# A change to a kernel

A Trainium2 kernel in raw Bass. Each change is traced through the code before it is run; then its result is given, and at the end why.

## The inputs

From the reference program:

~~~python
kernel_name = 'mk_gnn_preln_d2_gnn_r8_32d1f5'
~~~

The reference program's inputs, by name, type and shape:

~~~text
x: float32 [12500, 128]
src: int32 [200000]
dst: int32 [200000]
edge_type_4: int32 [200000]
edge_weight: float32 [200000]
L0_gnn_W1: float32 [4, 128, 128]
L0_gnn_root1: float32 [128, 128]
L0_gnn_b1: float32 [128]
L0_gnn_W2: float32 [4, 128, 128]
L0_gnn_root2: float32 [128, 128]
L0_gnn_b2: float32 [128]
L1_gnn_W: float32 [128, 128]
L1_gnn_b: float32 [128]
~~~

## The kernel

This version passes the check below. Parts that the changes do not touch are left out, as marked.

~~~python
import concourse.bass as bass
from concourse import mybir
from contextlib import ExitStack
P = 128
CG = 4
UG = 4
UC = CG * UG
RING = 4
# ... lines 9 to 14 stand in the diff
    fp32, bf16, i32 = mybir.dt.float32, mybir.dt.bfloat16, mybir.dt.int32
    ALU, ACT, AX = mybir.AluOpType, mybir.ActivationFunctionType, mybir.AxisListType.X
    REDUCE_MAX = bass.bass_isa.ReduceOp.max
    N, D = x.shape
    E = src.shape[0]
    R = W1.shape[0]
    RD = R * D
    NT = -(-N // P)
    last_rows = N - (NT - 1) * P
    ACC = max(NT * P, N + W)
    C = -(-E // P)
    tail_edges = E - (C - 1) * P
    NG = -(-C // CG)
    NU = -(-NG // UG)
    NI = -(-NU // RING)
    last_units = NU - (NI - 1) * RING
    last_chunks = C - (NU - 1) * UC
# ... lines 32 to 46 stand in the diff
        def sb(name, shape, dt=fp32):
            return ctx.enter_context(nc.sbuf_tensor(name, shape, dt))
        def sem(name):
            return ctx.enter_context(nc.semaphore(name))
        acc = sb("acc", [P, ACC])
        src_col, code_col = sb("src_col", [P, C], i32), sb("code_col", [P, C], i32)
        key_col, rel, key0 = sb("key_col", [P, C]), sb("rel", [P, C]), sb("key0", [P, C])
        type_col = sb("type_col", [P, C], bf16)
        w_col, sw_col = sb("w_col", [P, C]), sb("sw_col", [P, C])
        base_f = sb("base_f", [P, NG])
        base_i = sb("base_i", [1, NG], i32)
        first_node = sb("first_node", [P, NU * UG])
        idx = sb("idx", [P, NSLOT], i32)
        rows = sb("rows", [P, NSLOT, D])
        win = sb("win", [P, WIN])
        wide = win[:, 0:2 * UC * RW].rearrange("p (a c w) -> p a c w", a=2, w=RW)
        window = win[:, 0:NSLOT * W].rearrange("p (s w) -> p s w", w=W)
        gwindow = win[:, 0:RD]
# ... lines 65 to 71 stand in the diff
        gagg = st[:, 0, :]
        first_f = st[:, 1, 0:P]
        W1s, W2s = sb("W1s", [P, R, D]), sb("W2s", [P, R, D])
        W3s, W3T = sb("W3s", [P, D]), sb("W3T", [P, D])
        root1s, root2s = sb("root1s", [P, D]), sb("root2s", [P, D])
        b1s, b2s = sb("b1s", [P, 1]), sb("b2s", [P, 1])
        b3z, b3row = sb("b3z", [P, D]), sb("b3row", [P, D])
        ident = sb("ident", [P, P])
        zeros = sb("zeros", [P, P])
# ... lines 81 to 89 stand in the diff
        small = sb("small", [1, 4])
        flag = sb("flag", [1, 1], i32)
        gtmp = sb("gtmp", [P, 6])
        bank = [ctx.enter_context(nc.psum_tensor(f"bank{k}", [P, 512], fp32)) for k in range(8)]
        list_ps, first_ps, base_ps, w3_ps, ext_ps, extg_ps = bank[4:8], bank[3], bank[4], bank[5], bank[6], bank[7]
        half_ps, mix_ps, wide_ps, own0_ps, turn_ps = bank[0:4], bank[4], bank[5], bank[6], bank[7]
        own_ps = turn_ps[:, P:2 * P]
        agg_ps, fin_ps = bank[0:4], bank[4:6]
        s_first, s_first_f, s_first_t = sem("s_first"), sem("s_first_f"), sem("s_first_t")
        s_list = [sem(f"s_list{k}") for k in range(4)]
        s_weights = sem("s_weights")
        s_const, s_const_d = sem("s_const"), sem("s_const_d")
        s_cast_a, s_cast_d = sem("s_cast_a"), sem("s_cast_d")
        s_turned = sem("s_turned")
        s_copied_d, s_copied_a = sem("s_copied_d"), sem("s_copied_a")
        s_base, s_base_c = sem("s_base"), sem("s_base_c")
        s_ext, s_ext_t, s_ext_b, s_extg = sem("s_ext"), sem("s_ext_t"), sem("s_ext_b"), sem("s_extg")
        s_flag = sem("s_flag")
        s_w3, s_w3c = sem("s_w3"), sem("s_w3c")
        s_clear = sem("s_clear")
        s_step = sem("s_step")
        s_hold = sem("s_hold")
# ... lines 112 to 124 stand in the diff
            sem(n) for n in ("s_gs", "s_gwindow", "s_gagg", "s_gagg_sb", "s_gmix", "s_gacc"))
        def wait(eng, s, v):
            if isinstance(v, int) and v <= 0:
                return
            eng.wait_ge(s, v)
        def hold(eng):
            eng.sem_inc(s_hold)
        def first(b, n):
            return isinstance(b, int) and b < n
        def units(eng, unit, whole=True):
            def body(i, n):
                for v in range(n):
                    unit(i, v)
            if whole:
                body(0, RING)
            with eng.Fori(1, NI - 2) as i:
                body(i, RING)
            body(NI - 2, RING)
            body(NI - 1, last_units)
# ... lines 144 to 149 left out
        def fours(eng, tile):
            for v in range(XR):
                tile(v, v, 0)
            with eng.Fori(1, NT // XR) as i:
                for v in range(XR):
                    tile(i * XR + v, v, i)
            for v in range(NT % XR):
                tile(NT // XR * XR + v, v, NT // XR)
        def groups_of(u):
            return range(UG) if not isinstance(u, int) else range(min(UG, NG - u * UG))
        def chunks_of(u):
            return UC if not isinstance(u, int) else min(UC, C - u * UC)
        def group_chunks(u, q):
            return CG if not isinstance(u, int) else min(CG, C - (u * UG + q) * CG)
        def columns(t, n=1):
            return acc[:, bass.ds(t * P, n * P)]
        def row_base(r, slot):
            v, k = divmod(slot, UC)
            last = v < last_units - 1 or (v == last_units - 1 and k < last_chunks)
# ... lines 169 to 184 stand in the diff
            weights = ((W1s[:, :, :], W1.rearrange("r f o -> f r o")), (root1s[:, :], root1),
                       (b1s[:, :], b1.rearrange("(p a) -> p a", a=1)), (W3s[:, :], W3),
                       (b3z[0:1, :], b3.rearrange("(p a) -> p a", p=1)),
                       (W2s[:, :, :], W2.rearrange("r f o -> f r o")), (root2s[:, :], root2),
                       (b2s[:, :], b2.rearrange("(p a) -> p a", a=1)))
# ... lines 190 to 201 stand in the diff
                    tile1_out(i * XR + v, v, True)
            for t in range(whole * XR, NT):
                tile1_out(t, t % XR, t < NT - XR)
            def tile2_out(t, s, i):
                eng.wait_ge(s_fin_a, t + (NT + 1))
                eng.dma_start(table2[bass.ds(t * P, P), :], st[:, s, 0:D]).then_inc(s_stored[s], 16)
                eng.wait_ge(s_fin_d, t + 1)
                eng.dma_start(x2[bass.ds(t * P, P), :], st[:, s, D:2 * D]).then_inc(s_stored[s], 16)
            tiles(eng, tile2_out)
            def load_x2(t, s):
                eng.dma_start(x_rows[:, s, :], x2[bass.ds(t * P, P), :]).then_inc(s_load[s], 16)
# ... lines 213 to 216 left out
            def tile_out(t, s, more):
                eng.wait_ge(s_fin_d, t + (NT + 1))
                n = last_rows if isinstance(t, int) and t == NT - 1 else P
                eng.dma_start(out[bass.ds(t * P, n), :], st[0:n, s, 0:D]).then_inc(s_stored[s], 16)
# ... lines 221 to 225 left out
            for t in range(NT - 2, NT):
# ... lines 227 to 233 stand in the diff
            eng.affine_select(out=ident[:, :], in_=ident[:, :], compare_op=ALU.not_equal, fill=1.0,
                              base=0, pattern=[[-1, P]], channel_multiplier=1).then_inc(s_const, 1)
            eng.iota(iota[:, :], [[1, RD]], base=0, channel_multiplier=0,
# ... lines 237 to 269 stand in the diff
            with eng.Else():
                for k in range(NSLOT):
                    eng.wait_ge(s_row[k], 16)
# ... lines 273 to 279 stand in the diff
                eng.dma_start(to[:, 0:full].rearrange("p (t e) -> p t e", e=P),
# ... lines 281 to 285 left out
                              arr[(C - 1) * P:E].rearrange("(p e) -> p e", p=1)).then_inc(s_list[a], 16)
                if tail_edges < P:
                    eng.dma_start(to[rest:rest + 1, full + tail_edges:full + P],
                                  arr[E - (P - tail_edges):E].rearrange("(p e) -> p e", p=1)).then_inc(s_list[a], 16)
            for a in (0, 2):
                eng.wait_ge(s_list[a], 16 * LIST_LOADS)
                eng.activation(lists[a][:, 0:full], lists[a][:, 0:full].bitcast(i32), ACT.Copy)
                part = lists[a][0:C - full, full:full + P]
                eng.activation(part, part.bitcast(i32), ACT.Copy).then_inc(s_cast_a, 1)
            def copy_lists(a):
                for t in range(MB):
# ... lines 297 to 299 left out
                    eng.activation((type_col if a == 0 else w_col)[:, t * 512:t * 512 + w], list_ps[n % 4][:, 0:w],
# ... lines 301 to 316 stand in the diff
                eng.activation(hT[:, s, :], turn_ps[:, 0:P], ACT.Copy).then_inc(s_hT, 1)
            def prep(r, t, s):
                wait(eng, s_fin, t + (r * NT - 1))
                hold(eng)
                if r == 0:
                    eng.activation(tile_T[:, s, :], columns(t), ACT.Relu, bias=b1s[:, 0:1]).then_inc(s_prep, 1)
                else:
                    eng.activation(tile_T[:, s, :], columns(t), ACT.Copy).then_inc(s_prep, 1)
            def finish0(t, s, n):
# ... lines 326 to 329 left out
                hold(eng)
                eng.activation(columns(t), own_ps, ACT.Identity, bias=b2s[:, 0:1]).then_inc(s_own_sb, 1)
            def finish1(t, s, n, events):
                root_of_var(t + events, s, 1)
                eng.wait_ge(s_shift, t + (events + 1))
                eng.wait_ge(s_stored[s], n * 32 + stored_by(1, 0))
                normalise(st[:, s, 0:D], fin_ps[s][:, 0:D], s, 0).then_inc(s_fin_a, 1)
            def first_round():
# ... lines 338 to 341 left out
                                   half_ps[v % 2 * 2 + h][:, 0:w * RW], ACT.Copy).then_inc(s_sums, 1)
# ... lines 343 to 352 stand in the diff
                            sums_out(u - 1, v - 1, q, 2)
# ... lines 354 to 365 stand in the diff
                            eng.wait_ge(s_own0_add, u - 1)
                            prep(0, u - 2, v % 2)
                units(eng, unit)
                sums_out(NU - 1, NU - 1, 0, 2)
                sums_out(NU - 1, NU - 1, 1, NG - (NU - 1) * UG - 2)
                finish0(NT - 3, (NT - 3) % 2, (NT - 3) // 2)
                eng.wait_ge(s_acc, NG)
# ... lines 373 to 377 left out
            def fast(r):
# ... lines 379 to 385 stand in the diff
                units(eng, unit)
# ... lines 387 to 399 stand in the diff
                            eng.activation(gagg, agg_ps[0][:, :], ACT.Copy).then_inc(s_gagg_sb, 1)
                eng.wait_ge(s_gacc, (r + 1) * C * NT)
# ... lines 402 to 417 stand in the diff
                fast(1)
                fast(2)
# ... lines 420 to 426 stand in the diff
            eng.transpose(first_ps[:, 0:P], first_f, ident[:, :]).then_inc(s_first_t, 1)
# ... lines 428 to 431 left out
            for n in range(4 * MB):
# ... lines 433 to 437 left out
                for t in range(4 * t4, min(4 * t4 + 4, CT)):
                    k = min(P, C - t * P)
                    ins = eng.transpose(list_ps[n % 4][:, (t % 4) * P:(t % 4) * P + k], lists[a][0:k, t * P:(t + 1) * P],
                                        ident[0:k, 0:k])
                ins.then_inc(s_turned, 1)
            eng.wait_ge(s_const_d, N_CONST_D)
            eng.wait_ge(*copied(4 * MB - 4))
            eng.wait_ge(s_copied_d, 2 * MB)
            eng.matmul(base_ps[:, 0:NG], row0[:, :], key_col[:, 0:C:CG], start=True, stop=True).then_inc(s_base, 1)
            eng.wait_ge(*copied(4 * MB - 3))
            eng.wait_ge(s_weights, 16 * N_WEIGHTS)
            eng.transpose(w3_ps[:, 0:P], W3s[:, :], ident[:, :])
            eng.matmul(w3_ps[:, P:P + D], row0[:, :], b3z[:, :], start=True, stop=True).then_inc(s_w3, 1)
            eng.wait_ge(s_copied_a, 2 * MB)
            eng.wait_ge(s_ext, 1)
            eng.transpose(ext_ps[0:5, 0:P], ext[:, :], ident[:, :]).then_inc(s_ext_t, 1)
            eng.wait_ge(s_ext_b, 1)
            eng.matmul(extg_ps[:, 0:5], extb[:, :], ident[0:5, 0:5], start=True, stop=True).then_inc(s_ext_t, 1)
            eng.wait_ge(s_base_c, 1)
            eng.wait_ge(s_w3c, 1)
            eng.wait_ge(s_flag, 1)
            narrow = eng.value_load(flag[0:1, 0:1], min_val=0, max_val=1)
            def mix(rhs, w):
# ... lines 461 to 469 stand in the diff
                eng.matmul(own0_ps[:, 0:P], root1s[:, :], hT[:, s, :], start=True, stop=True).then_inc(s_own0, 1)
            def finish0(t, s, x_slot):
# ... lines 472 to 477 left out
                eng.matmul(own_ps, x_rows[:, x_slot, :], ident[:, :], start=False, stop=True).then_inc(s_own, 1)
            def finish(r, t, s):
                eng.wait_ge(s_prep, t + (r * NT + 1))
                if r == 1 and first(t, 2):
                    eng.wait_ge(s_fin_a, NT)
                    eng.wait_ge(s_acc, NG)
                elif r == 1:
                    eng.wait_ge(s_fin_a, t + (NT - 1))
                elif first(t, 2):
                    eng.wait_ge(s_fin_a, 2 * NT)
                wait(eng, s_fin_d, t + ((r - 1) * NT - 1))
                if r == 1:
                    eng.transpose(fin_ps[s][:, 0:D], tile_T[:, s, :], ident[:, :]).then_inc(s_fin, 1)
                else:
                    eng.matmul(fin_ps[s][:, 0:D], tile_T[:, s, :], W3T[:, :], start=True, stop=True).then_inc(s_fin, 1)
            def first_round():
                def mix_unit(u, v, w):
                    eng.wait_ge(s_sums, u * 2 + 2)
                    wait(eng, s_acc, u * UG)
                    mix(lambda k: sums[:, v % 2, 0:w, k * W:(k + 1) * W], w * W).then_inc(s_mix, 1)
                def unit(i, v):
                    u = i * RING + v
                    for q in range(UG):
                        h = q // 2
                        if q in groups_of(u):
                            n = group_chunks(u, q)
                            g = u * UG + q
# ... lines 505 to 518 stand in the diff
                    if not first(u, 2):
                        finish0(u - 2, v % 2, (v - 2) % XR)
                units(eng, unit)
                mix_unit(NU - 1, NU - 1, NG - (NU - 1) * UG)
                for t in range(NT - 2, NT):
                    finish0(t, t % 2, t % XR)
            def fast(r):
                def unit(i, v):
                    u = i * RING + v
                    eng.wait_ge(s_window, u + ((r - 1) * NU + 1))
                    if not first(u, RING) or r > 1:
                        eng.wait_ge(s_acc, u * UG + (r * NG - (RING - 1) * UG) if not first(u, RING) else r * NG)
                    for q in groups_of(u):
                        n = group_chunks(u, q)
                        for k in range(n):
                            slot = v * UC + q * CG + k
                            eng.wait_ge(s_row[slot], i * 16 + (row_base(r, slot) + 16))
                            ins = eng.matmul(agg_ps[v][:, q * W:(q + 1) * W], rows[:, slot, :], window[:, slot, :],
                                             start=(k == 0), stop=(k == n - 1))
                    ins.then_inc(s_agg, 1)
                    if not first(u, 2):
# ... lines 540 to 542 left out
                units(eng, unit)
                for t in range(NT - 2, NT):
# ... lines 545 to 554 stand in the diff
                        eng.wait_ge(s_gwindow, event)
                        if r == 0:
                            eng.matmul(agg_ps[0][:, :], rows[:, 0, :], gwindow, start=True, stop=True).then_inc(s_gagg, 1)
                            eng.wait_ge(s_gagg_sb, event)
                            mix(lambda k: gagg[:, k * P:(k + 1) * P], P).then_inc(s_gmix, 1)
                        else:
# ... lines 561 to 568 stand in the diff
                        finish(r, t, v)
                eng.wait_ge(s_gacc, (r + 1) * C * NT)
                (fours if r == 0 else tiles)(eng, tile)
            with eng.If(narrow == 1):
                first_round()
                fast(1)
                fast(2)
# ... lines 576 to 582 stand in the diff
                steps[0] += 1
                ins.then_inc(s_step, 1)
# ... lines 585 to 589 left out
            eng.memset(eps[:, :], LN_EPS).then_inc(s_const_d, 1)
            eng.memset(zeros[:, :], 0.0).then_inc(s_const_d, 1)
            eng.memset(row0[0:1, :], 1.0).then_inc(s_const_d, 1)
# ... lines 593 to 598 stand in the diff
            eng.tensor_copy(part, part.bitcast(i32)).then_inc(s_cast_d, 1)
            for t in range(MB):
                w = min(512, C - t * 512)
                lo = t * 512
                eng.wait_ge(s_turned, MB + t + 1)
                eng.wait_ge(s_copied_a, t + 1)
                eng.tensor_copy(src_col[:, lo:lo + w], list_ps[(MB + t) % 4][:, 0:w])
                eng.scalar_tensor_tensor(out=code_col[:, lo:lo + w], in0=list_ps[(MB + t) % 4][:, 0:w], scalar=float(R),
                                         in1=type_col[:, lo:lo + w], op0=ALU.mult, op1=ALU.add).then_inc(s_copied_d, 1)
# ... lines 608 to 616 left out
            eng.tensor_copy(base_i[0:1, :], base_ps[0:1, 0:NG])
            link(eng.tensor_copy(base_f[:, :], base_ps[:, 0:NG]))
            eng.sem_inc(s_base_c)
            eng.wait_ge(s_copied_d, 2 * MB)
            gf = C // CG
            cf = gf * CG
            eng.wait_ge(s_const, 4)
            link(eng.tensor_tensor(first_node[:, 0:NG], base_f[:, :], first_node[:, 0:NG], ALU.subtract))
            eng.tensor_reduce(ext[:, 4:5], first_node[:, 0:NG], axis=AX, op=ALU.min)
            link(eng.tensor_tensor(
                rel[:, 0:cf].rearrange("p (g j) -> p g j", j=CG), key_col[:, 0:cf].rearrange("p (g j) -> p g j", j=CG),
                base_f[:, 0:gf].unsqueeze(2).to_broadcast([P, gf, CG]), ALU.subtract))
# ... lines 629 to 632 left out
            eng.tensor_scalar(ext[:, 4:5], ext[:, 4:5], -1.0, None, ALU.mult)
            link(eng.tensor_scalar(ext[:, 1:4:2], ext[:, 1:4:2], -1.0, None, ALU.mult))
            eng.sem_inc(s_ext)
            link(eng.scalar_tensor_tensor(out=key0[:, :], in0=type_col[:, :], scalar=float(W), in1=rel[:, :],
                                          op0=ALU.mult, op1=ALU.add))
# ... lines 638 to 648 left out
            link(eng.reciprocal(wscale[:, :], wscale[:, :]))
            link(eng.tensor_scalar(sw_col[:, :], w_col[:, :], extg[:, 3:4], wscale[:, 0:1], ALU.add, ALU.mult))
            link(eng.tensor_scalar(small[:, 0:1], extg[0:1, 0:1], float(W), None, ALU.is_lt))
            link(eng.tensor_scalar(small[:, 1:2], extg[0:1, 1:2], 0.0, None, ALU.is_le))
            link(eng.tensor_scalar(small[:, 3:4], extg[0:1, 4:5], float(P), None, ALU.is_le))
# ... lines 654 to 680 stand in the diff
                wait(eng, s_acc, g + r * NG)
# ... lines 682 to 686 left out
            def finish1(t, s, n, events):
                eng.wait_ge(s_fin, t + (NT + 1))
                mean_and_var(t + events, s, [fin_ps[s][:, 0:D]])
                eng.wait_ge(s_stored[s], n * 32 + stored_by(1, 0))
                eng.tensor_tensor(st[:, s, D:2 * D], fin_ps[s][:, 0:D], b3row[:, :], ALU.add).then_inc(s_fin_d, 1)
                eng.tensor_copy(columns(t), zeros[:, :]).then_inc(s_zero, 1)
                scale_and_shift(t + events, s, 1)
            def finish2(t, s, n):
                eng.wait_ge(s_fin, t + (2 * NT + 1))
                eng.wait_ge(s_stored[s], n * 16 + stored_by(2, 0))
                eng.wait_ge(s_load[s], n * 16 + (x_loads(s) + 16))
                eng.tensor_tensor(st[:, s, 0:D], fin_ps[s][:, 0:D], x_rows[:, s, :], ALU.add).then_inc(s_fin_d, 1)
            def sums_ready(r):
# ... lines 700 to 710 stand in the diff
                    for q in range(w):
                        add(0, u * UG + q, mix_ps[:, q * W:(q + 1) * W])
                def unit(i, v):
                    u = i * RING + v
# ... lines 715 to 729 stand in the diff
                                c = u * UC + (q * CG + k)
# ... lines 731 to 737 stand in the diff
                        if q == 2 and not first(u, 1):
                            adds(u - 1, v - 1, UG)
                        if q == 3 and not first(u, 1):
                            eng.wait_ge(s_acc, u * UG)
                            add_own0(u - 1)
                units(eng, unit)
                adds(NU - 1, NU - 1, NG - (NU - 1) * UG)
                eng.wait_ge(s_acc, NG)
                add_own0(NT - 1)
            def fast(r):
                code, wt = (code_col, sw_col) if r < 2 else (src_col, w_col)
                def compare(c, v, n):
                    eng.tensor_tensor(window[:, v * UC:v * UC + n, :], iota[:, 0:W].unsqueeze(1).to_broadcast([P, n, W]),
                                      rel[:, bass.ds(c, n)].unsqueeze(2).to_broadcast([P, n, W]), ALU.is_equal).then_inc(s_eq, 1)
                def weigh(c, v, n, u):
                    eng.wait_ge(s_eq, u + ((r - 1) * NU + 1))
                    slots = window[:, v * UC:v * UC + n, :]
                    eng.tensor_tensor(slots, slots, wt[:, bass.ds(c, n)].unsqueeze(2).to_broadcast([P, n, W]),
                                      ALU.mult).then_inc(s_window, 1)
                if r == 1:
                    eng.wait_ge(s_half, 2 * NU)
                for u in range(RING):
                    take_idx(code, u * UC, u, UC)
                for u in range(RING):
                    compare(u * UC, u, UC)
                    weigh(u * UC, u, UC, u)
                sums_ready(r)
                def unit(i, v):
                    u = i * RING + v
                    eng.wait_ge(s_agg, u + ((r - 1) * NU + 1))
                    ahead = not isinstance(u, int) or u + RING < NU
                    n = chunks_of(u + RING) if ahead else 0
                    c = u * UC + RING * UC
                    for q in groups_of(u):
                        add(r, u * UG + q, agg_ps[v][:, q * W:(q + 1) * W])
# ... lines 773 to 776 left out
                        if ahead and q == 2:
                            weigh(c, v, n, u + RING)
                    if not first(u, 2):
# ... lines 780 to 786 stand in the diff
                for t in range(NT - 2, NT):
                    finish(t, t % 2, t // 2)
            def general(r):
# ... lines 790 to 806 stand in the diff
                    with eng.Fori(0, NT) as v:
# ... lines 808 to 810 left out
                        eng.tensor_tensor(at, key_col[:, bass.ds(c, 1)], start, ALU.subtract).then_inc(s_gs, 1)
                        if r == 0:
# ... lines 813 to 816 left out
                            eng.tensor_tensor(ok, ok, key, ALU.mult).then_inc(s_gs, 1)
                            eng.tensor_tensor(at, at, ty, ALU.add).then_inc(s_gs, 1)
                            eng.wait_ge(s_gs, so_far + 5)
                            eng.tensor_tensor(at, at, ok, ALU.mult).then_inc(s_gs, 1)
# ... lines 821 to 824 left out
                        eng.tensor_scalar(gwindow[:, 0:width], iota[:, 0:width], at, wt,
                                          ALU.is_equal, ALU.mult).then_inc(s_gwindow, 1)
# ... lines 827 to 829 left out
                        eng.tensor_tensor(a, a, mix_ps[:, 0:P], ALU.add).then_inc(s_gacc, 1)
# ... lines 831 to 842 stand in the diff
            with eng.If(narrow == 1):
# ... lines 844 to 849 left out
N_CONST_D = 3
N_WEIGHTS = 8
_INS = ['x', 'src', 'dst', 'edge_type_4', 'edge_weight', 'L0_gnn_W1', 'L0_gnn_root1', 'L0_gnn_b1', 'L0_gnn_W2',
        'L0_gnn_root2', 'L0_gnn_b2', 'L1_gnn_W', 'L1_gnn_b']
def kernel(**inputs):
# ... lines 855 to 860 left out
    for name in _INS:
        a = _np.ascontiguousarray(inputs[name])
        arrays[f"in_{name}_dram"] = a
        args.append(nc.dram_tensor(f"in_{name}_dram", a.shape, _mybir.dt.from_np(a.dtype), kind="ExternalInput").ap())
    x = inputs['x']
    args.append(nc.dram_tensor("out_0_dram", tuple(x.shape), _mybir.dt.float32, kind="ExternalOutput").ap())
# ... lines 867 to 869 left out
~~~

## The check

Each version is built for the chip and then run in the instruction-level simulator with its race detector on. The run must end, and the outputs must be finite and agree with the reference within bounds. A version can fail by a data race, a semaphore race, a deadlock, NaN or inf, wrong values, a read of memory that it has not written, or a refusal by the build. The simulator fills memory that was never written with NaN and refuses most reads of bytes that still belong to an earlier tile.

## Change 1, to the kernel above

~~~diff
--- before.py
+++ after.py
@@ -9,6 +9,7 @@
 NSLOT = RING * UC
 W = 48
 XR = 4
+BT = 7
 LN_EPS = 1e-5
 RANGE_EPS = 1e-8
 def build(nc, x, src, dst, etype, weight, W1, root1, b1, W2, root2, b2, W3, b3, out):
@@ -32,15 +33,19 @@
     CT = -(-C // P)
     MB = -(-CT // 4)
     RW = R * W
+    NB = NT // BT
+    RAW = RING * UG
     WIN = max(2 * UC * RW, 4 * CT * P)
     full = (CT - 1) * P
     rest = C - full - 1
     LIST_LOADS = (CT > 1) + (rest > 0) + 1 + (tail_edges < P)
+    assert NT % BT == 0 and RING == XR
     assert D == P and RD == 512 and NU == NT and NT % 2 == 0 and last_units == 2 and NI > 4
     assert NG <= 512 and MB >= 4 and CT > 1 and NSLOT <= P and NG > (NU - 1) * UG + 2
+    table0 = nc.dram_tensor("table0", (NT * P, D), fp32, kind="Internal").ap()
     table1 = nc.dram_tensor("table1", (NT * P, RD), fp32, kind="Internal").ap()
     table2 = nc.dram_tensor("table2", (NT * P, D), fp32, kind="Internal").ap()
-    gathered = (x, table1.rearrange("n (r d) -> (n r) d", d=D), table2)
+    gathered = (table0, table1.rearrange("n (r d) -> (n r) d", d=D), table2)
     x2 = nc.dram_tensor("x2", (NT * P, D), fp32, kind="Internal").ap()
     ctx = ExitStack()
     with ctx:
@@ -65,7 +70,7 @@
         lists = [win[:, a * CT * P:(a + 1) * CT * P] for a in range(4)]
         sums = sb("sums", [P, 2, UG, RW])
         x_rows = sb("x_rows", [P, XR, D])
-        h_rows = sb("h_rows", [P, 2, D])
+        h_rows = sb("h_rows", [P, XR, D])
         hT = sb("hT", [P, 2, P])
         tile_T = sb("tile_T", [P, 2, P])
         st = sb("st", [P, 2, RD])
@@ -81,9 +86,9 @@
         row0 = sb("row0", [P, P])
         iota = sb("iota", [P, RD])
         eps = sb("eps", [P, 1])
-        stats = sb("stats", [P, 2, CG + 1, 6])
-        mv = sb("mv", [P, 2, CG + 1, 2])
-        std, rstd, shift = (sb(n, [P, 2, CG + 1]) for n in ("std", "rstd", "shift"))
+        stats = sb("stats", [P, 2, BT, 6])
+        mv = sb("mv", [P, 2, BT, 2])
+        std, rstd, shift = (sb(n, [P, 2, BT]) for n in ("std", "rstd", "shift"))
         ext, extg = sb("ext", [P, 5]), sb("extg", [P, 5])
         extm, extb = sb("extm", [5, 1]), sb("extb", [5, P])
         wscale = sb("wscale", [P, 1])
@@ -112,13 +117,15 @@
         s_idx, s_eq, s_window = sem("s_idx"), sem("s_eq"), sem("s_window")
         s_row = [sem(f"s_row{k}") for k in range(NSLOT)]
         s_agg, s_acc = sem("s_agg"), sem("s_acc")
-        s_stats, s_mv, s_std, s_rstd, s_shift, s_norm = (
-            sem(n) for n in ("s_stats", "s_mv", "s_std", "s_rstd", "s_shift", "s_norm"))
+        s_stats, s_mv, s_std, s_rstd, s_shift, s_norm, s_tab = (
+            sem(n) for n in ("s_stats", "s_mv", "s_std", "s_rstd", "s_shift", "s_norm", "s_tab"))
         s_wide, s_half, s_sums, s_mix = (sem(n) for n in ("s_wide", "s_half", "s_sums", "s_mix"))
         s_hturn, s_hT, s_own0, s_own0_add = (sem(n) for n in ("s_hturn", "s_hT", "s_own0", "s_own0_add"))
         s_prep, s_fin, s_fin_a, s_fin_d = (sem(n) for n in ("s_prep", "s_fin", "s_fin_a", "s_fin_d"))
         s_own, s_own_sb, s_zero = sem("s_own"), sem("s_own_sb"), sem("s_zero")
         s_load = [sem(f"s_load{k}") for k in range(XR)]
+        s_hload = [sem(f"s_hload{k}") for k in range(XR)]
+        s_x, s_tabled = [sem(f"s_x{b}") for b in range(NB)], sem("s_tabled")
         s_stored = [sem("s_stored0"), sem("s_stored1")]
         s_gidx, s_grow = sem("s_gidx"), sem("s_grow")
         s_gs, s_gwindow, s_gagg, s_gagg_sb, s_gmix, s_gacc = (
@@ -169,16 +176,33 @@
             return 16 * r * (NI - 1 + last)
         def stored_by(r, n):
             return 16 * ((0, 0, 3 * NT // 2)[r] if r != 1 else NT // 2) + 16 * n * (1, 2, 1)[r]
+        def block(b):
+            return acc[:, b * BT * P:(b + 1) * BT * P].rearrange("p (t d) -> p t d", d=D)
+        def block_parts(b):
+            if b < NB - 1:
+                return [(0, BT, P)]
+            return [(0, BT - 1, P), (BT - 1, BT, last_rows)]
+        TABLED = 16 * sum(len(block_parts(b)) for b in range(NB))
+        def x_blocks(b):
+            return 16 * len(block_parts(b))
         def x_loads(s):
             return 16 * len(range(s, NT, XR))
-        block = ctx.enter_context(nc.Block())
-        @block.sync
+        program = ctx.enter_context(nc.Block())
+        @program.sync
         def _(eng):
             first_edges = src[0:P * P].rearrange("(p e) -> p e", e=P)
             eng.dma_start(first_f.bitcast(i32), first_edges).then_inc(s_first, 16)
+            for b in range(NB):
+                for lo, hi, n in block_parts(b):
+                    eng.dma_start(block(b)[0:n, lo:hi, :],
+                                  x[(b * BT + lo) * P:(b * BT + hi - 1) * P + n, :].rearrange("(t p) d -> p t d", p=n)
+                                  ).then_inc(s_x[b], 16)
             def load_x(t, s):
                 n = last_rows if isinstance(t, int) and t == NT - 1 else P
                 eng.dma_start(x_rows[0:n, s, :], x[bass.ds(t * P, n), :]).then_inc(s_load[s], 16)
+            def load_h(t, s):
+                n = last_rows if isinstance(t, int) and t == NT - 1 else P
+                eng.dma_start(h_rows[0:n, s, :], table0[bass.ds(t * P, n), :]).then_inc(s_hload[s], 16)
             for t in range(XR):
                 load_x(t, t)
             eng.wait_ge(s_const_d, N_CONST_D)
@@ -190,12 +214,21 @@
             assert len(weights) == N_WEIGHTS
             for to, fr in weights:
                 eng.dma_start(to, fr).then_inc(s_weights, 16)
+            for b in range(NB):
+                eng.wait_ge(s_tab, b + 1)
+                for lo, hi, n in block_parts(b):
+                    eng.dma_start(table0[(b * BT + lo) * P:(b * BT + hi - 1) * P + n, :].rearrange("(t p) d -> p t d", p=n),
+                                  block(b)[0:n, lo:hi, :]).then_inc(s_tabled, 16)
+            eng.wait_ge(s_tabled, TABLED)
+            for t in range(XR):
+                load_h(t, t)
             def tile1_out(t, v, more):
                 eng.wait_ge(s_fin_a, t + 1)
                 eng.dma_start(table1[bass.ds(t * P, P), :], st[:, v % 2, :]).then_inc(s_stored[v % 2], 16)
                 if more:
                     eng.wait_ge(s_own, t + 1)
                     load_x(t + XR, v)
+                    load_h(t + XR, v)
             whole = (NT - XR) // XR
             with eng.Fori(0, whole) as i:
                 for v in range(XR):
@@ -227,7 +260,7 @@
                 tile_out(t, t % 2, False)
             for s in range(2):
                 eng.wait_ge(s_stored[s], stored_by(2, NT // 2))
-        @block.gpsimd
+        @program.gpsimd
         def _(eng):
             eng.memset(ident[:, :], 0.0).then_inc(s_const, 1)
             eng.wait_ge(s_const, 1)
@@ -237,33 +270,35 @@
                      allow_small_or_imprecise_dtypes=True).then_inc(s_const, 1)
             eng.iota(first_node[:, :], [[P, NU], [0, UG]], base=0, channel_multiplier=0,
                      allow_small_or_imprecise_dtypes=True).then_inc(s_const, 1)
-            def gather(r, slot, signal):
+            def gather(table, slot, signal):
                 eng.indirect_dma_start(
-                    out=rows[:, slot, :], out_offset=None, in_=gathered[r][:, :],
+                    out=rows[:, slot, :], out_offset=None, in_=table[:, :],
                     in_offset=bass.IndirectOffsetOnAxis(ap=idx[:, slot:slot + 1], axis=0)).then_inc(signal, 16)
-            def gather_unit(r, i, v):
+            def gather_unit(table, r, i, v):
                 u = i * RING + v
                 eng.wait_ge(s_idx, u + (r * NU + 1))
                 hold(eng)
                 for k in range(chunks_of(u)):
-                    gather(r, v * UC + k, s_row[v * UC + k])
+                    gather(table, v * UC + k, s_row[v * UC + k])
             for v in range(RING):
-                gather_unit(0, 0, v)
+                gather_unit(x, 0, 0, v)
             eng.wait_ge(s_flag, 1)
             narrow = eng.value_load(flag[0:1, 0:1], min_val=0, max_val=1)
             def table_ready(r):
-                if r > 0:
+                if r == 0:
+                    eng.wait_ge(s_tabled, TABLED)
+                else:
                     for s in range(2):
                         eng.wait_ge(s_stored[s], stored_by(r, 0))
             def fast(r):
                 table_ready(r)
-                units(eng, lambda i, v: gather_unit(r, i, v), whole=r > 0)
+                units(eng, lambda i, v: gather_unit(gathered[r], r, i, v), whole=r > 0)
             def general(r):
                 table_ready(r)
                 with eng.Fori(0, C) as c:
                     eng.wait_ge(s_gidx, c + (r * C + 1))
                     hold(eng)
-                    gather(r, 0, s_grow)
+                    gather(gathered[r], 0, s_grow)
             with eng.If(narrow == 1):
                 for r in range(3):
                     fast(r)
@@ -273,7 +308,7 @@
                 eng.sem_inc(s_clear)
                 for r in range(3):
                     general(r)
-        @block.scalar
+        @program.scalar
         def _(eng):
             for a, arr in ((0, etype), (1, src), (2, dst), (3, weight)):
                 to = lists[a] if arr is weight else lists[a].bitcast(i32)
@@ -301,16 +336,28 @@
                                    ACT.Copy).then_inc(s_copied_a, 1)
             copy_lists(0)
             copy_lists(3)
-            eng.memzero(acc[:, :]).then_inc(s_zero, 1)
-            eng.wait_ge(s_const_d, N_CONST_D)
-            eng.wait_ge(s_weights, 16 * N_WEIGHTS)
-            eng.wait_ge(s_flag, 1)
-            narrow = eng.value_load(flag[0:1, 0:1], min_val=0, max_val=1)
             def root_of_var(e, p, n):
                 eng.wait_ge(s_mv, e + 1)
                 eng.activation(std[:, p, 0:n], mv[:, p, 0:n, 1], ACT.Sqrt, bias=eps[:, 0:1]).then_inc(s_std, 1)
             def normalise(out_rows, in_rows, p, k):
-                return eng.activation(out_rows, in_rows, ACT.Relu, bias=shift[:, p, k:k + 1], scale=rstd[:, p, k:k + 1])
+                n = out_rows.shape[0]
+                return eng.activation(out_rows, in_rows, ACT.Relu, bias=shift[0:n, p, k:k + 1], scale=rstd[0:n, p, k:k + 1])
+            eng.wait_ge(s_const_d, N_CONST_D)
+            root_of_var(0, 0, BT)
+            for b in range(NB):
+                if b + 1 < NB:
+                    root_of_var(b + 1, (b + 1) % 2, BT)
+                eng.wait_ge(s_shift, b + 1)
+                for lo, hi, n in block_parts(b):
+                    for t in range(lo, hi):
+                        a = block(b)[0:n, t, :]
+                        ins = normalise(a, a, b % 2, t)
+                ins.then_inc(s_tab, 1)
+            eng.wait_ge(s_tabled, TABLED)
+            eng.memzero(acc[:, 0:ACC // 2]).then_inc(s_zero, 1)
+            eng.wait_ge(s_weights, 16 * N_WEIGHTS)
+            eng.wait_ge(s_flag, 1)
+            narrow = eng.value_load(flag[0:1, 0:1], min_val=0, max_val=1)
             def own_turned(t, s):
                 eng.wait_ge(s_hturn, t + 1)
                 wait(eng, s_own0, t - 1)
@@ -343,10 +390,10 @@
                 def unit(i, v):
                     u = i * RING + v
                     for q in range(UG):
-                        n = group_chunks(u, q) if q in groups_of(u) else 0
+                        n = group_chunks(u, q) if first(u, RING) else 0
                         g, p = u * UG + q, q % 2
                         if n:
-                            root_of_var(g, p, n + (q == 0))
+                            root_of_var(NB + g, p, n)
                         if q == 0 and not first(u, 3):
                             finish0(u - 3, (v - 3) % 2, i * 2 + (v - 3) // 2)
                         if q < 2 and not first(u, 1):
@@ -354,12 +401,10 @@
                         if q == 2:
                             own_turned(u, v % 2)
                         if n:
-                            eng.wait_ge(s_shift, g + 1)
+                            eng.wait_ge(s_shift, NB + g + 1)
                             for k in range(n):
                                 slot = rows[:, v * UC + q * CG + k, :]
                                 ins = normalise(slot, slot, p, k)
-                            if q == 0:
-                                ins = normalise(h_rows[:, v % 2, :], x_rows[:, v, :], p, n)
                             ins.then_inc(s_norm, 1)
                         if q == UG - 1 and not first(u, 2):
                             eng.wait_ge(s_acc, u * UG)
@@ -379,7 +424,7 @@
                 def unit(i, v):
                     u = i * RING + v
                     if r == 1 and not first(u, 2):
-                        finish1(u - 2, v % 2, i * 2 + (v - 2) // 2, NG)
+                        finish1(u - 2, v % 2, i * 2 + (v - 2) // 2, NB + RAW)
                     if not first(u, 1):
                         eng.wait_ge(s_acc, u * UG + (r * NG + UG) if not isinstance(u, int) else r * NG + min(u * UG + UG, NG))
                         prep(r, u - 1, (v - 1) % 2)
@@ -387,13 +432,10 @@
                 prep(r, NT - 1, (NT - 1) % 2)
                 if r == 1:
                     for t in range(NT - 2, NT):
-                        finish1(t, t % 2, t // 2, NG)
+                        finish1(t, t % 2, t // 2, NB + RAW)
             def general(r):
                 if r == 0:
                     with eng.Fori(0, C) as c:
-                        root_of_var(c, 0, 1)
-                        eng.wait_ge(s_shift, c + 1)
-                        normalise(rows[:, 0, :], rows[:, 0, :], 0, 0).then_inc(s_norm, 1)
                         with eng.Fori(0, NT) as v:
                             event = c * NT + v + 1
                             eng.wait_ge(s_gagg, event)
@@ -402,16 +444,13 @@
                 def tile(t, v, i):
                     s = v % 2
                     if r == 0:
-                        root_of_var(t + C, 0, 1)
-                        eng.wait_ge(s_shift, t + (C + 1))
-                        normalise(h_rows[:, s, :], x_rows[:, v, :], 0, 0).then_inc(s_norm, 1)
                         own_turned(t, s)
                         eng.wait_ge(s_own0_add, t + 1)
                     prep(r, t, s)
                     if r == 0:
                         finish0(t, s, i * 2 + v // 2)
                     elif r == 1:
-                        finish1(t, s, i, C + NT)
+                        finish1(t, s, i, NB)
                 (fours if r == 0 else tiles)(eng, tile)
             with eng.If(narrow == 1):
                 first_round()
@@ -420,7 +459,7 @@
             with eng.Else():
                 for r in range(3):
                     general(r)
-        @block.tensor
+        @program.tensor
         def _(eng):
             eng.wait_ge(s_const, 2)
             eng.wait_ge(s_first_f, 1)
@@ -461,9 +500,10 @@
                 for k in range(R):
                     ins = eng.matmul(mix_ps[:, 0:w], W1s[:, k, :], rhs(k), start=(k == 0), stop=(k == R - 1))
                 return ins
-            def own_turn(t, s):
+            def own_turn(i, t, slot):
+                eng.wait_ge(s_hload[slot], i * 16 + 16)
                 wait(eng, s_own_sb, t - 2)
-                eng.transpose(turn_ps[:, 0:P], h_rows[:, s, :], ident[:, :]).then_inc(s_hturn, 1)
+                eng.transpose(turn_ps[:, 0:P], h_rows[:, slot, :], ident[:, :]).then_inc(s_hturn, 1)
             def own0(t, s):
                 eng.wait_ge(s_hT, t + 1)
                 wait(eng, s_own0_add, t)
@@ -505,14 +545,18 @@
                             eng.wait_ge(s_wide, g + 1)
                             if q % 2 == 0:
                                 wait(eng, s_sums, u * 2 + (h - 3))
-                            eng.wait_ge(s_norm, g + 1)
+                            if first(u, RING):
+                                eng.wait_ge(s_norm, g + 1)
                             for k in range(n):
+                                if not first(u, RING):
+                                    slot = v * UC + q * CG + k
+                                    eng.wait_ge(s_row[slot], i * 16 + (row_base(0, slot) + 16))
                                 ins = eng.matmul(half_ps[v % 2 * 2 + h][:, q % 2 * RW:(q % 2 + 1) * RW], rows[:, v * UC + q * CG + k, :],
                                                  wide[:, v % 2, q * CG + k, :], start=(k == 0), stop=(k == n - 1))
                             if q % 2 == 1 or q == groups_of(u)[-1]:
                                 ins.then_inc(s_half, 1)
                         if q == 1:
-                            own_turn(u, v % 2)
+                            own_turn(i, u, v)
                             if not first(u, 1):
                                 mix_unit(u - 1, v - 1, UG)
                     own0(u, v % 2)
@@ -545,10 +589,7 @@
                     finish(r, t, t % 2)
             def general(r):
                 with eng.Fori(0, C) as c:
-                    if r == 0:
-                        eng.wait_ge(s_norm, c + 1)
-                    else:
-                        eng.wait_ge(s_grow, c * 16 + (r * C * 16 + 16))
+                    eng.wait_ge(s_grow, c * 16 + (r * C * 16 + 16))
                     hold(eng)
                     with eng.Fori(0, NT) as v:
                         event = c * NT + v + (r * C * NT + 1)
@@ -561,8 +602,7 @@
                             eng.matmul(mix_ps[:, 0:P], rows[:, 0, :], gwindow[:, 0:P], start=True, stop=True).then_inc(s_gmix, 1)
                 def tile(t, v, i):
                     if r == 0:
-                        eng.wait_ge(s_norm, t + (C + 1))
-                        own_turn(t, v % 2)
+                        own_turn(i, t, v)
                         own0(t, v % 2)
                         finish0(t, v % 2, v)
                     else:
@@ -576,7 +616,7 @@
             with eng.Else():
                 for r in range(3):
                     general(r)
-        @block.vector
+        @program.vector
         def _(eng):
             steps = [0]
             def link(ins):
@@ -593,6 +633,31 @@
             eng.wait_ge(s_first_t, 1)
             for u in range(RING):
                 eng.tensor_copy(idx[:, u * UC:(u + 1) * UC], first_ps[:, u * UC:(u + 1) * UC]).then_inc(s_idx, 1)
+            def mean_and_var(e, p, sources):
+                hold(eng)
+                for k, rows_k in enumerate(sources):
+                    ins = eng.bn_stats(stats[0:rows_k.shape[0], p, k, :], rows_k)
+                ins.then_inc(s_stats, 1)
+                eng.wait_ge(s_stats, e + 1)
+                hold(eng)
+                for k, rows_k in enumerate(sources):
+                    n = rows_k.shape[0]
+                    ins = eng.bn_aggr(mv[0:n, p, k, :], stats[0:n, p, k, :])
+                ins.then_inc(s_mv, 1)
+            def scale_and_shift(e, p, n):
+                eng.wait_ge(s_std, e + 1)
+                eng.reciprocal(rstd[:, p, 0:n], std[:, p, 0:n]).then_inc(s_rstd, 1)
+                eng.wait_ge(s_rstd, e + 1)
+                eng.scalar_tensor_tensor(out=shift[:, p, 0:n], in0=mv[:, p, 0:n, 0], scalar=-1.0, in1=rstd[:, p, 0:n],
+                                         op0=ALU.mult, op1=ALU.mult).then_inc(s_shift, 1)
+            def table_stats(b):
+                eng.wait_ge(s_x[b], x_blocks(b))
+                mean_and_var(b, b % 2, [block(b)[0:n, t, :] for lo, hi, n in block_parts(b) for t in range(lo, hi)])
+            EARLY = 3
+            table_stats(0)
+            for b in range(1, EARLY):
+                table_stats(b)
+                scale_and_shift(b - 1, (b - 1) % 2, BT)
             eng.wait_ge(s_list[1], 16 * LIST_LOADS)
             eng.tensor_copy(lists[1][:, 0:full], lists[1][:, 0:full].bitcast(i32))
             part = lists[1][0:C - full, full:full + P]
@@ -654,27 +719,17 @@
             link(eng.tensor_tensor(small[:, 2:3], small[:, 0:1], small[:, 1:2], ALU.mult))
             link(eng.tensor_tensor(small[:, 2:3], small[:, 2:3], small[:, 3:4], ALU.mult))
             eng.tensor_copy(flag[:, :], small[:, 2:3]).then_inc(s_flag, 1)
+            for b in range(EARLY, NB):
+                table_stats(b)
+                scale_and_shift(b - 1, (b - 1) % 2, BT)
+            scale_and_shift(NB - 1, (NB - 1) % 2, BT)
             eng.wait_ge(s_w3, 1)
             eng.tensor_copy(W3T[:, :], w3_ps[:, 0:P])
             eng.tensor_copy(b3row[:, :], w3_ps[:, P:P + D]).then_inc(s_w3c, 1)
+            eng.wait_ge(s_tabled, TABLED)
+            eng.memset(acc[:, ACC // 2:ACC], 0.0).then_inc(s_zero, 1)
             eng.wait_ge(s_flag, 1)
             narrow = eng.value_load(flag[0:1, 0:1], min_val=0, max_val=1)
-            def mean_and_var(e, p, sources):
-                hold(eng)
-                for k, rows_k in enumerate(sources):
-                    ins = eng.bn_stats(stats[:, p, k, :], rows_k)
-                ins.then_inc(s_stats, 1)
-                eng.wait_ge(s_stats, e + 1)
-                hold(eng)
-                for k in range(len(sources)):
-                    ins = eng.bn_aggr(mv[:, p, k, :], stats[:, p, k, :])
-                ins.then_inc(s_mv, 1)
-            def scale_and_shift(e, p, n):
-                eng.wait_ge(s_std, e + 1)
-                eng.reciprocal(rstd[:, p, 0:n], std[:, p, 0:n]).then_inc(s_rstd, 1)
-                eng.wait_ge(s_rstd, e + 1)
-                eng.scalar_tensor_tensor(out=shift[:, p, 0:n], in0=mv[:, p, 0:n, 0], scalar=-1.0, in1=rstd[:, p, 0:n],
-                                         op0=ALU.mult, op1=ALU.mult).then_inc(s_shift, 1)
             def add(r, g, sums_ps):
                 base = eng.value_load(base_i[0:1, bass.ds(g, 1)], min_val=0, max_val=N - 1)
                 a = acc[:, bass.ds(base, W)]
@@ -700,11 +755,11 @@
                 if r == 1:
                     eng.wait_ge(s_own_sb, NT)
                 elif r == 2:
-                    eng.wait_ge(s_zero, NT + 1)
+                    eng.wait_ge(s_zero, NT + 2)
             def take_idx(code, c, v, n):
                 eng.tensor_copy(idx[:, v * UC:v * UC + n], code[:, bass.ds(c, n)]).then_inc(s_idx, 1)
             def first_round():
-                eng.wait_ge(s_zero, 1)
+                eng.wait_ge(s_zero, 2)
                 def adds(u, v, w):
                     eng.wait_ge(s_mix, u + 1)
                     wait(eng, s_own0_add, u)
@@ -715,15 +770,12 @@
                     for q in range(UG):
                         n = group_chunks(u, q) if q in groups_of(u) else 0
                         g, p = u * UG + q, q % 2
+                        raw = n if first(u, RING) else 0
+                        if raw:
+                            for k in range(n):
+                                eng.wait_ge(s_row[v * UC + q * CG + k], 16)
+                            mean_and_var(NB + g, p, [rows[:, v * UC + q * CG + k, :] for k in range(n)])
                         if n:
-                            for k in range(n):
-                                slot = v * UC + q * CG + k
-                                eng.wait_ge(s_row[slot], i * 16 + (row_base(0, slot) + 16))
-                            sources = [rows[:, v * UC + q * CG + k, :] for k in range(n)]
-                            if q == 0:
-                                eng.wait_ge(s_load[v], i * 16 + 16)
-                                sources.append(x_rows[:, v, :])
-                            mean_and_var(g, p, sources)
                             if q == 0 and not first(u, 2):
                                 eng.wait_ge(s_half, u * 2 - 2)
                             for k in range(n):
@@ -731,7 +783,8 @@
                                 ins = eng.tensor_scalar(wide[:, v % 2, q * CG + k, :], iota[:, 0:RW], key0[:, bass.ds(c, 1)],
                                                         sw_col[:, bass.ds(c, 1)], ALU.is_equal, ALU.mult)
                             ins.then_inc(s_wide, 1)
-                            scale_and_shift(g, p, n + (q == 0))
+                            if raw:
+                                scale_and_shift(NB + g, p, n)
                         if q == 1 and not first(u, 1) and (not isinstance(u, int) or u + RING - 1 < NU):
                             eng.wait_ge(s_half, u * 2)
                             take_idx(src_col, u * UC + (RING - 1) * UC, (v - 1) % RING, chunks_of(u + RING - 1))
@@ -780,7 +833,7 @@
                         finish(u - 2, v % 2, i * 2 + (v - 2) // 2)
                 def finish(t, s, n):
                     if r == 1:
-                        finish1(t, s, n, NG)
+                        finish1(t, s, n, NB + RAW)
                     else:
                         finish2(t, s, n)
                 units(eng, unit)
@@ -790,17 +843,13 @@
                 code, weights = ((src_col, sw_col), (code_col, sw_col), (src_col, w_col))[r]
                 if r == 0:
                     eng.wait_ge(s_clear, 1)
-                    eng.wait_ge(s_zero, 1)
+                    eng.wait_ge(s_zero, 2)
                 sums_ready(r)
                 pre, per = 3, 8 if r == 0 else 2
                 with eng.Fori(0, C) as c:
                     start, at, wt, ty, ok, key = (gtmp[:, k:k + 1] for k in range(6))
                     done = c * (NT * per + pre) + (0, C * (NT * 8 + 3), C * (NT * 10 + 6))[r]
                     eng.tensor_copy(idx[:, 0:1], code[:, bass.ds(c, 1)]).then_inc(s_gidx, 1)
-                    if r == 0:
-                        eng.wait_ge(s_grow, c * 16 + 16)
-                        mean_and_var(c, 0, [rows[:, 0, :]])
-                        scale_and_shift(c, 0, 1)
                     eng.memset(start, 0.0).then_inc(s_gs, 1)
                     eng.tensor_copy(wt, weights[:, bass.ds(c, 1)]).then_inc(s_gs, 1)
                     eng.tensor_scalar(ty, type_col[:, bass.ds(c, 1)], float(P), 1.0, ALU.mult, ALU.add).then_inc(s_gs, 1)
@@ -831,12 +880,9 @@
                         eng.wait_ge(s_gacc, event)
                 def tile(t, v, i):
                     if r == 0:
-                        eng.wait_ge(s_load[v], i * 16 + 16)
-                        mean_and_var(t + C, 0, [x_rows[:, v, :]])
-                        scale_and_shift(t + C, 0, 1)
                         add_own0(t)
                     elif r == 1:
-                        finish1(t, v, i, C + NT)
+                        finish1(t, v, i, NB)
                     else:
                         finish2(t, v, i)
                 (fours if r == 0 else tiles)(eng, tile)
~~~

### Trace

1. Hunks in order.
- Constants: `BT = 7`, `NB = NT // BT`, `RAW = RING * UG`, asserts, and a new DRAM tensor `table0`, which replaces `x` in `gathered`.
- Buffers: `h_rows` grows to XR slots; `stats`, `mv`, `std`, `rstd`, `shift` become BT wide.
- Semaphores: new `s_tab`, `s_hload`, `s_x`, `s_tabled`.
- Sync: loads `x` blocks into `acc`, stores the normalised blocks to `table0`, loads `h_rows` from it.
- GpSimd: first RING units gather from `x`; later units, and the general path, gather from `table0` after `s_tabled`.
- Scalar: after `copy_lists(0)` and `copy_lists(3)` come the table's `root_of_var`/`normalise` loop and a clear of half of `acc`; only the first RING units are normalised in place afterwards.
- Tensor: `own_turn` reads `h_rows` by slot; waits on `s_norm` give way to `s_row` or `s_grow`.
- Vector: `mean_and_var` and `scale_and_shift` move ahead of the list casts, three `table_stats` calls run early, the rest follow `s_flag`; half of `acc` is cleared; `s_zero` thresholds rise by one.

2. Space. `h_rows` goes from 2 to 4 slots of 128 fp32, adding 1024 bytes per partition. `stats` goes from 2·5·6 to 2·7·6 fp32, adding 96 bytes; `mv` adds 32 and the three small tensors 16 each. Growth is about 1.2 KB.

3. Partial rows. The last block has parts (0, 6, 128) and (6, 7, last_rows). Does `root_of_var` read unwritten `mv` for partitions at or above last_rows? It reads `mv[:, p, 0:7, 1]`, all partitions. Slot 6 of the same parity was filled by block NB-3 on 128 partitions, since the EARLY loop needs NB of at least 3. The bytes are stale but written, and `normalise` takes `shift[0:n, ...]`. `load_h` of tile NT-1 likewise leaves older rows of tile NT-1-XR in that slot. This closes.

4. Which rows are normalised twice or not at all? Units 0 to 3 gather `x`, and `first(u, RING)` is true only there, so they get `mean_and_var(NB + g, ...)`, g from 0 to 15. In the loop `u` is not an int and `first` is False; in the two last trips `u` is at least RING. Those use `table0`. Event numbers run 0..NB-1, then NB..NB+15, then `finish1` starts at NB+RAW. In the general path there are no raw groups and `finish1` starts at NB. The numbers join without a gap.

5. Parity buffers between Scalar and Vector. `scale_and_shift(2)` overwrites `shift[:, 0]`, which `normalise` of block 0 reads. It waits `s_std` >= 3, and `root_of_var(2)` stands after block 0's normalise in Scalar's stream; the Trainium skill gives ScalarE's queue as strict FIFO. `table_stats(2)` overwrites `mv[:, 0]` after `scale_and_shift(0)`, which had waited for `s_std` >= 1. Ordered, provided the first of those waits is met.

6. Clear of `acc`. Both halves wait for `s_tabled` >= TABLED, which counts every store from `acc`, and `s_zero` >= 2 needs both halves. `finish1` adds NT more, so `s_zero` >= NT + 2 in round 2 agrees.

7. Now the wait in step 5 itself: can `s_std` reach 1 where Vector first needs it? Vector runs
`table_stats(0)`, then for b = 1: `table_stats(1)` and `scale_and_shift(0, 0, BT)`, whose first line is `eng.wait_ge(s_std, e + 1)`, that is `s_std` >= 1. After this loop comes `eng.wait_ge(s_list[1], 16 * LIST_LOADS)`, the cast of `lists[1]` and its `s_cast_d` increment, and later the copies of list 1 out of `list_ps`. All of that stands behind the wait.

8. Who raises `s_std` to 1? Only `root_of_var`, on Scalar. Its first printed call is `root_of_var(0, 0, BT)`, and the order there is `copy_lists(0)`, `copy_lists(3)`, `eng.wait_ge(s_const_d, N_CONST_D)`, `root_of_var(0, 0, BT)`. The `s_const_d` wait is harmless: its three memsets precede Vector's loop. The question is whether both `copy_lists` calls can finish while Vector stands at `s_std` >= 1.

9. `copy_lists(a)` reads `list_ps[n % 4]`, which Tensor fills by transposes, one `s_turned` increment for each n in `range(4 * MB)`. Vector reads list 1 with `eng.wait_ge(s_turned, MB + t + 1)` and bank `(MB + t) % 4`, so list 1 occupies n = MB .. 2·MB-1. Lists 0 and 3 cannot both occupy n = 0 .. MB-1, so one of them lies at n >= 2·MB. With list 0 in the first block (type_col is consumed with `s_copied_a` >= t + 1), list 3 is that one. For MB = 4 the banks of list 1 are n = 4..7, and list 3's earliest possible n is 8.

10. Tensor must therefore pass all of list 1's transposes before Scalar can finish `copy_lists(3)`. Does list 1 need Vector? `lists[1]` arrives as int32 through `.bitcast(i32)` and becomes fp32 only by Vector's `tensor_copy`, signalled by `s_cast_d`. The transpose of it needs that result. Then the four banks recycle: n = MB + 4 overwrites the bank of n = MB, which Vector alone empties through its copies into `src_col` and `code_col`. Tensor's exact waits (lines 433 to 437) are left out, but `copied(...)` and `s_cast_d` exist for this purpose; without such waits the earlier version would have transposed uncast words or overwritten live banks.

11. Could some other path lift the knot? The `x` loads on Sync are issued early and need no engine, so `table_stats(0)` and `(1)` finish. GpSimd raises neither `s_std` nor `s_cast_d`. Sync next waits on `s_tab`, which also needs Scalar. No hidden part of Vector's cast can precede the loop, since the diff shows the whole cast following it. The cycle is: Vector at `s_std` >= 1 waits for Scalar's `root_of_var(0)`; Scalar in `copy_lists(3)` waits for `s_turned`; Tensor at list 1 waits for Vector's `s_cast_d`.

12. Remaining places, briefly. Tensor's `s_row` waits use the same `row_base` expression that Vector used. `own_turn` waits `s_hload[slot]` at i·16 + 16, and `load_h(t + XR, v)` follows `s_own` >= t + 1, so the slot has been read by then. In the general path, `s_grow` replaces `s_norm`, consistent with already normalised rows.

13. Weighing: the table arithmetic and its parity buffers are consistent. The placement of two early `scale_and_shift` calls ahead of the list-1 cast, against a Scalar stream that takes its square roots only after list 3, forms a cycle on every schedule and in either branch of `narrow`. The only reservation is the left-out Tensor wait lines. The forecast is a hang during the list set-up, before any output.

Verdict before the run: it deadlocks (chance of passing: 6 in 100).

### Result

The version deadlocked.

~~~text
DeadlockException: Deadlock detected!
simulate(): machine quiescent with 11 timeline(s) still parked — deadlock:
  Core 0: DVE waits for ACT, ACT waits for PE, PE waits for DVE.
  The program has branches, so an instruction said to be still to come may never run.
  Core 0: DVE is stuck at I-6302 (Reciprocal, kernel.py:649): s_std (Sem198) is 0 and must be >= 1. ACT I-2618 (Activation, kernel.py:341) would add 1, but comes 6 instructions after I-2609, where ACT is stuck; 47 more instructions would add to it.
  Core 0: ACT is stuck at I-2609 (Activation, kernel.py:335): s_turned (Sem112) is 4 and must be >= 13. PE I-3912 (Matmult, kernel.py:479) would add 1, but comes 4 instructions after I-3908, where PE is stuck; 11 more instructions would add to it.
  Core 0: PE is stuck at I-3908 (EventSemaphore, just before kernel.py:479): s_cast_d (Sem111) is 0 and must be >= 1. DVE I-6329 (TensorCopy, kernel.py:664) would add 1, but comes 21 instructions after I-6302, where DVE is stuck.
  Core 0: PL is stuck at I-541 (TensorLoad, kern
~~~

## Trying a fix

Steps 7 to 11 found it: DVE's `s_std` >= 1, ACT's `s_turned` >= 13 and PE's `s_cast_d` >= 1 form the cycle. Only `table_stats(0)` should stay early. Separately, the change drops Vector's `s_load` wait, which likely also ordered `x_rows` for Tensor; `own_turn` restores it.

~~~diff
--- before.py
+++ after.py
@@ -503,4 +503,5 @@
             def own_turn(i, t, slot):
                 eng.wait_ge(s_hload[slot], i * 16 + 16)
+                eng.wait_ge(s_load[slot], i * 16 + 16)
                 wait(eng, s_own_sb, t - 2)
                 eng.transpose(turn_ps[:, 0:P], h_rows[:, slot, :], ident[:, :]).then_inc(s_hturn, 1)
@@ -654,5 +655,5 @@
                 eng.wait_ge(s_x[b], x_blocks(b))
                 mean_and_var(b, b % 2, [block(b)[0:n, t, :] for lo, hi, n in block_parts(b) for t in range(lo, hi)])
-            EARLY = 3
+            EARLY = 1
             table_stats(0)
             for b in range(1, EARLY):
~~~

With `EARLY = 1` no `s_std` wait precedes the list casts, and the later loop covers blocks 1 to NB - 1 in the same order, so event numbers and parity buffers are unchanged. The added `s_load` count equals the one Vector waited for, and `load_x` is issued before each matching `load_h`, so it cannot hang. The main risk is an ordering that the removed Vector waits supplied to a left-out line, which the hang hid. No buffer grows. Chance of passing: 77 in 100.

The patched version passed the check.

The pass confirms that the cycle is gone; the patched version was not run on a chip. `EARLY = 1` cures the fault, giving up the early statistics of blocks 1 and 2 and the early scaling of blocks 0 and 1. "Only `table_stats(0)` should stay early" is too strict: `table_stats(1)` has no `s_std` wait. To keep `EARLY = 3`, Scalar's first two square roots, with their `s_const_d` wait, could instead move ahead of `copy_lists(3)`, since Vector's second early `scale_and_shift` waits for `s_std` >= 2; this was not run. The `s_load` wait guesses at left-out lines and was not tested alone.

## Why change 1 failed

The rule comes from the code and the message: each engine runs its own stream in order, so a ring of waits, each behind the next one's missing increment, never opens. Before the change, Vector cast list 1 before it asked Scalar for any square root. A chip would hang too (not run), since the Trainium skill's hang page names unsatisfiable semaphore waits as a cause.

The trace in hindsight. Steps 7 to 11 decided it, and they hold. Step 9's bank reasoning agrees with the message: `s_turned` at 4 means PE finished four groups, consistent with MB = 4, and the 13 wanted would be list 3's first group at n = 12. Step 10 rested on left-out PE wait lines; the message settles that doubt by showing PE waiting for `s_cast_d` >= 1. Step 5's condition, "provided the first of those waits is met", was the one that failed, and the patched version meets it by placing that wait after the list set-up.

To carry over. When work on one engine is moved ahead of a set-up stage and waits for another engine, check whether that other engine's producing instruction still stands behind a stage that needs the first engine's later work.
